# A change to a kernel

A Trainium2 kernel in raw Bass. Each change is traced through the code before it is run; then its result is given, and at the end why.

## The inputs

From the reference program:

~~~python
kernel_name = 'mk_gnn_preln_d1_gnn_r32_5dee34'
~~~

The reference program's inputs, by name, type and shape:

~~~text
x: float32 [625, 768]
src: int32 [20000]
dst: int32 [20000]
L0_gnn_W1s: float32 [768, 768]
L0_gnn_b1s: float32 [768]
L0_gnn_W1d: float32 [768, 768]
L0_gnn_b1d: float32 [768]
L0_gnn_attn1: float32 [8, 96]
L0_gnn_ln1_w: float32 [768]
L0_gnn_ln1_b: float32 [768]
L0_gnn_Wos: float32 [768, 768]
L0_gnn_bos: float32 [768]
L0_gnn_Wod: float32 [768, 768]
L0_gnn_bod: float32 [768]
L0_gnn_attno: float32 [1, 768]
L0_gnn_lno_w: float32 [768]
L0_gnn_lno_b: float32 [768]
~~~

## The kernel

This version passes the check below. Parts that the changes do not touch are left out, as marked.

~~~python
import concourse.bass as bass
from concourse import mybir
from contextlib import ExitStack
P = 128
N = 625
NB = 5
NP = NB * P
D = 768
H = 8
HD = D // H
KC = D // P
E = 20000
TE = 125
TU = E // TE
QJ = 4
Q = TU // QJ
LO = 32
UN = 9
GI = 3
UI = 2 * UN
HA = 2
LU = 6
LG = 3
T = 162
assert T * P >= E + NB * (P - 1) and T % UI == 0
UK = T // UN
CH = 16
TC = 11
TP = CH * TC
L = TC * P
FW = D + H
EPS = 1e-5
SLOPE = 0.2
BIG = 1e30
BANK = 512
PIECES = [(0, 512, 0, BANK), (512, 682, 5 * BANK, 171), (682, FW, 7 * BANK, FW - 682)]
for c0, c1, at, step in PIECES:
    assert all((at + b * step) // BANK == (at + b * step + c1 - c0 - 1) // BANK for b in range(NB))
CHUNK = 4
CE = E // CHUNK
CTU = TU // CHUNK
UR = 8
UE = 4
UP = 8
PT = TU // NB
QG = 8
# ... lines 47 to 50 left out
ALU = mybir.AluOpType
ACT = mybir.ActivationFunctionType
AX = mybir.AxisListType
PROJ = [("T", 0), ("T", 1), ("D", 0), ("T", 2), ("D", 1), ("T", 3), ("D", 2), ("T", 4),
        ("D", 3), ("D", 4), ("F", 0), ("F", 1), ("F", 2), ("F", 3), ("F", 4)]
PART = {("D", 4): 0, ("F", 0): 1, ("F", 1): 2, ("F", 2): 3, ("F", 3): 4}
def live(s, back, n=T):
    return not isinstance(s, int) or 0 <= s - back < n
def tiles(eng, body, lag=0, n=T, un=UN, first=0):
    if first == 0:
        for s in range(un):
            body(s, s, 0)
    with eng.Fori(max(first // un, 1), n // un) as k:
        for j in range(un):
            body(k * un + j, j, k)
    for s in range(n, n + lag):
        body(s, s % un, s // un)
def gnn_program(nc, x, src, dst, W1s, b1s, W1d, b1d, attn1, ln1_w, ln1_b,
                Wos, bos, Wod, bod, attno, lno_w, lno_b, out):
    ctx = ExitStack()
    with ctx:
        def sb(name, shape, dt):
            return ctx.enter_context(nc.sbuf_tensor(name, shape, dt))
        def sem(name):
            return ctx.enter_context(nc.semaphore(name))
        tables = [nc.dram_tensor(f"fs_table{l}", (NP, FW), f32, kind="Internal").ap() for l in range(2)]
        dl_rows = nc.dram_tensor("dl_rows", (T, P), bf16, kind="Internal").ap()
        R1 = sb("R1", [P, T * P // 2], f32)
        onehotT = R1[:, :].bitcast(bf16)
        dst_row = [R1[0:TE, c * CE:(c + 1) * CE].bitcast(i32) for c in range(2)]
        GW, YW = UN * FW, 3 * FW + 3 * P
        R2W = max(GW + YW + 2 * L, TU * LO + Q * TE + 2 * Q * LO)
        R2 = sb("R2", [P, R2W], f32)
        G = [R2[:, i * FW:(i + 1) * FW] for i in range(UN)]
        Y = [R2[:, GW + i * D:GW + (i + 1) * D] for i in range(3)]
        WG = [R2[:, GW + i * FW:GW + (i + 1) * FW] for i in range(3)]
        oh_agg = [R2[:, GW + 3 * FW + i * P:GW + 3 * FW + (i + 1) * P] for i in range(3)]
        reset_f = R2[:, R2W - 2 * L:R2W - L]
        reset_b = R2[:, R2W - L:R2W]
        LT, FWD, BWD = (R2[:, i * L:(i + 1) * L] for i in range(3))
        assert 3 * L <= GW
        agg_v = [R2[:, i * D:(i + 1) * D] for i in range(3)]
        agg_e = [R2[:, (3 + i) * D:(4 + i) * D] for i in range(3)]
        lnw_row, lnb_row = (R2[:, (6 + i) * D:(7 + i) * D] for i in range(2))
        OH = R2[0:TE, 0:TU * LO // 2].bitcast(bf16).rearrange("p (t l) -> p t l", l=LO)
        OL = R2[0:TE, TU * LO // 2:TU * LO].bitcast(bf16).rearrange("p (t l) -> p t l", l=LO)
        OHT = R2[:, TU * LO:TU * LO + Q * TE].rearrange("p (q e) -> p q e", e=TE)
        raw = R2[0:80, TU * LO:TU * LO + 4 * TE].bitcast(i32).rearrange("q (v p) -> q v p", p=TE)
        rawf = R2[0:80, TU * LO + 4 * TE:TU * LO + 8 * TE].rearrange("q (v p) -> q v p", p=TE)
        CT = R2[:, TU * LO + Q * TE:TU * LO + Q * TE + Q * LO]
        TAB = R2[:, TU * LO + Q * TE + Q * LO:TU * LO + Q * TE + 2 * Q * LO]
        sel = [R2[0:TE, i * QJ * QG * LO:(i + 1) * QJ * QG * LO] for i in range(2)]
        perm_l = [[R2[0:TE, i * P // 2:(i + 1) * P // 2].bitcast(f16) for i in range(u, u + 3)]
                  for u in range(0, 3 * UP, 3)]
        at = 3 * UP * P // 2
        perm_r = [R2[0:TE, at + i * T // 2:at + (i + 1) * T // 2].bitcast(f16) for i in range(UP)]
        assert at + UP * T // 2 <= TU * LO // 2
        h0 = sb("h0", [P, NB, D], f32)
        R3 = sb("R3", [P, KC * NP], f32)
        hT = R3[:, :].rearrange("p (k n) -> p k n", k=KC)
        logits = R3[:, 0:TP * H]
        ulog = R3[:, TP * H:2 * TP * H]
        assert 2 * TP * H <= KC * NP
        Wm = sb("Wm", [P, KC, D], f32)
        bias = [sb(f"bias{i}", [P, D], f32) for i in range(2)]
        attn_row = sb("attn_row", [P, D], f32)
        FD = [sb(f"FD{i}", [P, NB * FW], bf16) for i in range(3)]
        ftile = [sb(f"ftile{i}", [P, FW], f32) for i in range(2)]
        utmp = sb("utmp", [P, D], f32)
        QD = FW * NB // 2 // P
# ... lines 121 to 129 left out
        iota_p = sb("iota_p", [P, 1], f32)
# ... lines 131 to 136 left out
        M = sb("M", [P, 5, P], f32)
# ... lines 138 to 150 left out
        TM = sb("TM", [P, NB], f32)
# ... lines 152 to 175 left out
        ps = ctx.enter_context(nc.psum_tensor("ps", [P, 4096], f32))
# ... lines 177 to 183 left out
        s_x = sem("s_x")
        s_wk = [sem(f"s_wk{k}") for k in range(KC)]
        s_wu = sem("s_wu")
        s_rows = sem("s_rows")
        s_attn = sem("s_attn")
# ... lines 189 to 204 left out
        s_perm = sem("s_perm")
        s_scaled0 = sem("s_scaled0")
        s_scaled1 = sem("s_scaled1")
        s_permd = sem("s_permd")
        s_zero = sem("s_zero")
        s_sorted = sem("s_sorted")
        s_dlt = sem("s_dlt")
        s_dlte = sem("s_dlte")
        s_dlw = sem("s_dlw")
        s_dlb = sem("s_dlb")
        s_vrep = sem("s_vrep")
        s_vt = sem("s_vt")
        s_vs = sem("s_vs")
        s_vse = sem("s_vse")
        s_edges = sem("s_edges")
        s_h = sem("s_h")
        s_pp = sem("s_pp")
        s_pe = sem("s_pe")
        s_fb = sem("s_fb")
# ... lines 224 to 262 left out
        s_radd = sem("s_radd")
        s_elu = sem("s_elu")
# ... lines 265 to 274 left out
        wmat = [[W1d, W1s], [Wod, Wos]]
        lnv = [(ln1_w, ln1_b), (lno_w, lno_b)]
        def row(v):
            return v.rearrange("(a n) -> a n", a=1)
        @block.sync
        def _(sp):
            for v, e in enumerate((dst, src)):
                sp.dma_start(raw[:, 2 * v:2 * v + 2, :], e.rearrange("(a q p) -> q a p", a=2, p=TE)
                             ).then_inc(s_load, 16)
            def drow(c):
                sp.dma_start(dst_row[c % 2], row(dst)[:, c * CE:(c + 1) * CE].partition_broadcast(TE)
                             ).then_inc(s_drow[c % 2], 16)
            drow(0)
            for b in range(NB):
                n = min(P, N - b * P)
                if n < P:
                    sp.wait_ge(s_zero, 1)
                sp.dma_start(h0[0:n, b, :], x[b * P:b * P + n, :]).then_inc(s_x, 16)
            drow(1)
            for c in range(2, CHUNK):
                sp.wait_ge(s_rank, (c - 1) * CTU)
                drow(c)
            def table_out(layer):
                for b in range(NB):
                    u = NB + b
                    sp.wait_ge(s_fu, layer * 2 * NB + u + 1)
                    sp.dma_start(tables[layer][b * P:(b + 1) * P, :], ftile[u % 2][:, :]).then_inc(s_tw[u % 2], 16)
            table_out(0)
            sp.wait_ge(s_dlte, 2)
            sp.dma_start(dl_rows[0:P, :], dlT[:, 0, :]).then_inc(s_dlw, 16)
            sp.dma_start(dl_rows[P:T, :], dlT[0:T - P, 1, :]).then_inc(s_dlw, 16)
            sp.wait_ge(s_dlw, 32)
            sp.dma_start(onehotT, dl_rows.rearrange("(a t) p -> a (t p)", a=1).partition_broadcast(P)
                         ).then_inc(s_dlb, 16)
            table_out(1)
            sp.wait_ge(s_pp, 2 * len(PROJ))
            for b in range(NB):
                n = min(P, N - b * P)
                sp.dma_start(Wm[0:n, b, :], x[b * P:b * P + n, :]).then_inc(s_x, 16)
            for b in range(NB):
                n = min(P, N - b * P)
                sp.wait_ge(s_res, b + 1)
                sp.dma_start(out[b * P:b * P + n, :], h0[0:n, b, :]).then_inc(s_out, 16)
            sp.wait_ge(s_out, NB * 16)
        @block.gpsimd
        def _(pool):
            def iota(o, pattern, base, mult):
                pool.iota(o, pattern, base=base, channel_multiplier=mult,
                          allow_small_or_imprecise_dtypes=True).then_inc(s_const, 1)
            iota(diff[:, :], [[1, P]], 0, -1)
            iota(iota_t[:, :], [[1, T + UN]], 0, 0)
            iota(iota_p[:, :], [[0, 1]], 0, 1)
            iota(ci[:, 0, :], [[1, P]], 0, 0)
            iota(pi[:, 0:1], [[0, 1]], 0, 1)
            pool.memset(h0[:, NB - 1, :], 0.0).then_inc(s_zero, 1)
            def permute(c):
                def step(t, j, k):
                    pool.wait_ge(s_perm, t + 1)
                    if live(t, UP, TU):
                        pool.wait_ge(s_permd, t - UP + 1)
                    pool.tensor_tensor(perm_l[j][2], perm_l[j][0], dcol1[:, bass.ds(t, 1)].to_broadcast([TE, P]),
                                       ALU.mult).then_inc(s_scaled1, 1)
                tiles(pool, step, n=(c + 1) * PT, un=UP, first=c * PT)
            def project(layer):
                parts = [[PART[PROJ[i + 1]] for i in range(PROJ.index(("DF"[u // NB], u % NB)) + 1)
                          if i + 1 < len(PROJ) and PROJ[i + 1] in PART
                          and (u == 0 or i > PROJ.index(("DF"[(u - 1) // NB], (u - 1) % NB)))]
                         for u in range(2 * NB)]
                pool.wait_ge(s_rows, (layer + 1) * 48)
                pool.wait_ge(s_attn, layer + 1)
                for u in range(2 * NB):
                    n, f, b = layer * 2 * NB + u, ftile[u % 2], u % NB
                    i = PROJ.index(("DF"[u // NB], b))
                    for part in parts[u] if layer == 0 else []:
                        permute(part)
                    pool.wait_ge(s_pe, layer * len(PROJ) + i + 1)
                    pool.tensor_tensor(f[:, 0:D], f[:, 0:D], bias[u // NB][:, :], ALU.add).then_inc(s_fb, 1)
                    pool.wait_ge(s_fb, n + 1)
                    if n:
                        pool.wait_ge(s_fu, n)
                    pool.tensor_tensor(utmp[:, :], f[:, 0:D], attn_row[:, :], ALU.mult).then_inc(s_um, 1)
                    if u < NB:
                        m, o = layer * NB + b + 1, b * FW
                        pool.wait_ge(s_hi, m)
                        pool.tensor_tensor(f[:, :], f[:, :], FD[0][:, o:o + FW], ALU.subtract).then_inc(s_r1, 1)
                        pool.wait_ge(s_mid, m)
                        pool.tensor_tensor(FD[2][:, o:o + FW], f[:, :], FD[1][:, o:o + FW], ALU.subtract).then_inc(s_fd, 1)
            def gather(layer, phase):
# ... lines 363 to 366 left out
                pool.tensor_copy(edge_ix[:, 0:GI], srcs[:, 0:GI]).then_inc(s_ix, 1)
                def step(s, j, k):
                    if j % GI == 0:
                        pool.wait_ge(s_ix, turn * (T // GI + 1) + k * (UI // GI) + j // GI + 1)
                        if phase == 0:
                            pool.wait_ge(s_zc, layer * T + s + GI)
                        elif live(s + GI - 1, UN):
                            pool.wait_ge(used, before + s + GI - UN)
                        at = (j + GI) % UI
                        pool.tensor_copy(edge_ix[:, at:at + GI], srcs[:, bass.ds(s + GI, GI)]).then_inc(s_ix, 1)
                    pool.indirect_dma_start(G[j % UN], None, tables[layer],
                                            bass.IndirectOffsetOnAxis(ap=edge_ix[:, j:j + 1], axis=0),
                                            compute_op=(ALU.add, ALU.bypass)[phase]
                                            ).then_inc((s_gs, s_ga)[phase][j % UN], 16)
                tiles(pool, step, un=UI)
            for layer in range(2):
                project(layer)
                if layer == 0:
                    pool.wait_ge(s_edges, 1)
                else:
                    pool.wait_ge(s_ln, 2)
                pool.wait_ge(s_tw[0], (layer + 1) * 32)
                pool.wait_ge(s_tw[1], (layer + 1) * 48)
                gather(layer, 0)
                pool.wait_ge(s_exd, layer + 1)
                gather(layer, 1)
                if layer == 0:
                    pool.wait_ge(s_less, 1)
                    for b in range(NB):
                        pool.wait_ge(s_relu, b + 1)
                        pool.tensor_tensor(h0[:, b, :], h0[:, b, :], agg_v[b % 3], ALU.add).then_inc(s_radd, 1)
                else:
                    pool.wait_ge(s_x, 2 * NB * 16)
                    for b in range(NB):
                        n = min(P, N - b * P)
                        pool.wait_ge(s_fin, b + 1)
                        pool.tensor_tensor(h0[0:n, b, :], h0[0:n, b, :], Wm[0:n, b, :], ALU.add).then_inc(s_res, 1)
        @block.scalar
        def _(act):
            def weights(layer):
                for i in range(2):
                    for k in range(KC):
                        if i:
                            act.wait_ge(s_wu, (2 * layer + i - 1) * KC + k + 1)
                        act.dma_start(Wm[:, k, :], wmat[layer][i][k * P:(k + 1) * P, :]).then_inc(s_wk[k], 16)
                    yield
            def small_rows(layer):
                for i in range(2):
                    act.dma_start(bias[i][:, :], row(bvec[layer][i]).partition_broadcast(P)).then_inc(s_rows, 16)
                act.dma_start(attn_row[:, :], row(attn_in[layer]).partition_broadcast(P)).then_inc(s_rows, 16)
                act.wait_ge(s_rows, (layer + 1) * 48)
                act.activation(attn_row[:, :], attn_row[:, :], ACT.Copy, scale=1.0 - SLOPE).then_inc(s_attn, 1)
            def project(layer, loads):
                def post(u):
                    n, f, b = layer * 2 * NB + u, ftile[u % 2], u % NB
                    act.wait_ge(s_um, n + 1)
                    heads = H if layer == 0 else 1
                    w = D // heads
                    for h in range(heads):
                        last = act.activation(utmp[:, h * w:(h + 1) * w], utmp[:, h * w:(h + 1) * w], ACT.Copy,
                                              scale=SLOPE / (1.0 - SLOPE), accum_out=f[:, D + h:D + h + 1])
                    if heads < H:
                        last = act.activation(f[:, D + heads:FW], ones[:, heads:H], ACT.Copy)
                    last.then_inc(s_fu, 1)
                    if u < NB:
                        o = b * FW
                        act.wait_ge(s_fu, n + 1)
                        act.activation(FD[0][:, o:o + FW], f[:, :], ACT.Copy).then_inc(s_hi, 1)
                        act.wait_ge(s_r1, layer * NB + b + 1)
                        act.activation(FD[1][:, o:o + FW], f[:, :], ACT.Copy).then_inc(s_mid, 1)
                u, waiting = 0, None
                for i, (kind, b) in enumerate(PROJ):
                    if layer == 0 and PROJ[min(i + 1, len(PROJ) - 1)] in PART:
                        if waiting is not None:
                            post(waiting)
                            waiting = None
                        permute(PART[PROJ[i + 1]])
                    act.wait_ge(s_pp, layer * len(PROJ) + i + 1)
                    if kind == "T":
                        act.activation(hT[:, :, b * P:(b + 1) * P], slot[i % 2].rearrange("p (k n) -> p k n", n=P),
                                       ACT.Copy).then_inc(s_pe, 1)
                        continue
                    if 2 <= u < NB + 2:
                        act.wait_ge(s_fd, layer * NB + u - 2 + 1)
                    elif u >= NB + 2:
                        act.wait_ge(s_tw[u % 2], (layer * (2 + u % 2) + (u - 2 - NB) // 2 + 1) * 16)
                    act.activation(ftile[u % 2][:, 0:D], slot[i % 2], ACT.Copy).then_inc(s_pe, 1)
                    if waiting is not None:
                        post(waiting)
                    waiting = u
                    u += 1
                    if u == NB:
                        next(loads)
                post(waiting)
            def permute(c):
                def step(t, j, k):
                    act.wait_ge(s_perm, t + 1)
                    if live(t, UP, TU):
                        act.wait_ge(s_permd, t - UP + 1)
                    act.activation(perm_l[j][1], perm_l[j][0], ACT.Copy,
                                   scale=scol[:, bass.ds(t, 1)]).then_inc(s_scaled0, 1)
                tiles(act, step, n=(c + 1) * PT, un=UP, first=c * PT)
            def scores(layer):
                def copy(s, j):
                    act.wait_ge(s_z, layer * T + s + 1)
                    if live(s, UN):
                        act.wait_ge(s_mul, layer * T + s - UN + 1)
                        act.wait_ge(s_u, layer * T + s - UN + 1)
                    act.activation(G[j], psz[j % 3], ACT.Copy).then_inc(s_zc, 1)
                def linear(s, j, k):
                    for i in range(j - LG + 1, j + 1):
                        act.wait_ge(s_gs[i], (layer * (T // UN) + k + 1) * 16)
                    rows = R2[:, (j - LG + 1) * FW:(j + 1) * FW].rearrange("p (t c) -> p t c", c=FW)
                    act.activation(ulog[:, bass.ds((s - LG + 1) * H, LG * H)].rearrange("p (t h) -> p t h", h=H),
                                   rows[:, :, D:FW], ACT.Copy).then_inc(s_u, LG)
                def heads(s, j):
                    act.wait_ge(s_yact, s + 1)
                    for h in range(H - HA, H):
                        y = Y[j % 3][:, h * HD:(h + 1) * HD]
                        last = act.activation(y, y, ACT.Copy, accum_out=logits[:, bass.ds(s * H + h, 1)])
                    last.then_inc(s_reda, 1)
                def step(s, j, k):
                    if live(s, 0):
                        copy(s, j)
                    if live(s, LU) and (j - LU) % UN % LG == LG - 1:
                        linear(s - LU, (j - LU) % UN, k - (j < LU))
                    if layer == 0 and live(s, LU + 1):
                        heads(s - LU - 1, (j - LU - 1) % UN)
                tiles(act, step, lag=LU + 1)
            def std_of(n):
                act.wait_ge(s_var, n + 1)
                act.activation(std[:, :], std[:, :], ACT.Sqrt).then_inc(s_std, 1)
                act.wait_ge(s_ln, n + 1)
# ... lines 500 to 506 left out
            for b in range(NB):
                act.activation(h0[:, b, :], h0[:, b, :], ACT.Relu, bias=nmr[:, b:b + 1],
                               scale=rstd[:, b:b + 1]).then_inc(s_h, 1)
            for layer in range(2):
                project(layer, loads)
                act.wait_ge(s_clear, layer + 1)
                scores(layer)
                if layer == 0:
                    loads = weights(1)
                    next(loads)
                    act.wait_ge(s_mul, T)
                    small_rows(1)
                    act.activation(h0[:, :, :], h0[:, :, :], ACT.Copy, bias=-1.0).then_inc(s_less, 1)
                act.wait_ge(s_m, layer + 1)
                act.activation(LT, LT, ACT.Exp).then_inc(s_ex, 1)
                if layer == 0:
                    def beside(s, j, k):
                        if live(s, 3):
                            act.wait_ge(s_agg, s - 2)
                        act.activation(WG[j % 3][:, D:FW], logits[:, bass.ds(s * H, H)], ACT.Copy).then_inc(s_wd, 1)
                    act.wait_ge(s_exd, 1)
                    tiles(act, beside)
                act.wait_ge(s_agg, (layer + 1) * T)
                for v, r in zip(lnv[layer], (lnw_row, lnb_row)):
                    act.dma_start(r, row(v).partition_broadcast(P)).then_inc(s_lnr, 16)
                act.wait_ge(s_rden, layer + 1)
                def sums(b):
                    if b >= 3:
                        act.wait_ge(s_elu, b - 2)
                    for c0, c1, at, step in PIECES:
                        last = act.activation(agg_v[b % 3][:, c0:min(c1, D)],
                                              ps[:, at + b * step:at + b * step + min(c1, D) - c0], ACT.Copy)
                    last.then_inc(s_sum, 1)
                if layer == 0:
                    for b in range(3):
                        sums(b)
                    for b in range(NB):
                        v = agg_v[b % 3]
                        act.wait_ge(s_div, b + 1)
                        act.activation(agg_e[b % 3], v, ACT.Exp).then_inc(s_exp, 1)
                        act.wait_ge(s_exp, b + 1)
                        act.activation(v, v, ACT.Relu).then_inc(s_relu, 1)
                        if b + 3 < NB:
                            sums(b + 3)
                else:
                    for b in range(NB):
                        if b >= 3:
                            act.wait_ge(s_elu, NB + b - 2)
                        for o, fn in ((agg_v[b % 3], ACT.Relu), (agg_e[b % 3], ACT.Exp)):
                            for c0, c1, at, step in PIECES:
                                last = act.activation(o[:, c0:min(c1, D)],
                                                      ps[:, at + b * step:at + b * step + min(c1, D) - c0], fn,
                                                      scale=rden[:, b, 0:1])
                        last.then_inc(s_sum, 1)
                std_of(layer + 1)
                for b in range(NB):
                    act.activation(h0[:, b, :], h0[:, b, :], ACT.Identity, bias=nmr[:, b:b + 1],
                                   scale=rstd[:, b:b + 1]).then_inc(s_nrm, 1)
        @block.vector
        def _(dve):
            own = [0]
            def link(ins):
                own[0] += 1
                ins.then_inc(s_dve, 1)
                dve.wait_ge(s_dve, own[0])
            def moments(b):
                dve.bn_stats(stats[:, b, 0, :], h0[:, b, 0:D // 2])
                link(dve.bn_stats(stats[:, b, 1, :], h0[:, b, D // 2:D]))
                link(dve.bn_aggr(mv[:, b, :], stats[:, b, :, :].rearrange("p a c -> p (a c)")))
            def norm(n):
                dve.tensor_scalar(std[:, :], mv[:, :, 1], EPS, None, ALU.add).then_inc(s_var, 1)
                dve.wait_ge(s_std, n + 1)
                link(dve.reciprocal(rstd[:, :], std[:, :]))
                dve.scalar_tensor_tensor(nmr[:, :], mv[:, :, 0], -1.0, rstd[:, :], ALU.mult, ALU.mult).then_inc(s_ln, 1)
# ... lines 581 to 586 left out
            dve.wait_ge(s_const, 5)
            dve.tensor_scalar(ident[:, :], diff[:, :], 0.0, None, ALU.is_equal)
            dve.tensor_scalar(identb[:, :], diff[:, :], 0.0, None, ALU.is_equal)
            dve.tensor_scalar(ltmask[:, :], diff[:, :], 0.0, None, ALU.is_lt)
            dve.tensor_scalar(shift_up[:, :], diff[:, :], float(H), None, ALU.is_equal)
            dve.tensor_scalar(shift_dn[:, :], diff[:, :], float(-H), None, ALU.is_equal)
            dve.tensor_copy(iota_h[:, :], iota_t[:, :])
            for m in (ci, pi):
# ... lines 595 to 618 left out
            for o, part in ((OH, 0), (OL, 1)):
                dve.tensor_tensor(o, hif[:, part, :].unsqueeze(2).to_broadcast([TE, TU, LO]),
                                  iota_t[0:TE, 0:LO].unsqueeze(1).to_broadcast([TE, TU, LO]),
                                  ALU.is_equal).then_inc(s_oh, 1)
            def ranks(c):
                def rank_of(t, j):
                    if j % 2 == 0 and live(t, UE, TU):
                        dve.wait_ge(s_rank, t - UE + 2)
                    dve.scalar_tensor_tensor(eqj[:, j % UE, :], dst_row[c % 2][:, bass.ds((t - c * CTU) * TE, TE)],
                                             dcol[:, bass.ds(t, 1)], ltmask[0:TE, 0:TE], ALU.is_equal, ALU.mult,
                                             accum_out=rank[:, bass.ds(t, 1)]).then_inc(s_rank, 1)
# ... lines 630 to 675 left out
            def select(g):
                w, tt = QG * QJ * LO, slice(g * QG * QJ, (g + 1) * QG * QJ)
                dve.wait_ge(s_look, g + 1)
                dve.tensor_tensor(sel[g % 2], ps[0:TE, w * (g % 4):w * (g % 4 + 1)],
                                  OL[:, tt, :].rearrange("p t l -> p (t l)"), ALU.mult).then_inc(s_sel, 1)
                dve.wait_ge(s_sel, g + 1)
                link(dve.tensor_reduce(pos[:, tt], sel[g % 2].rearrange("p (t l) -> p t l", l=LO), AX.X, ALU.add))
# ... lines 683 to 700 left out
            def permute(t, j, k):
                if live(t, UP, TU):
                    dve.wait_ge(s_permd, t - UP + 1)
                dve.tensor_scalar(perm_l[j][0], iota_h[0:TE, 0:P], hif[:, 0, bass.ds(t, 1)], None, ALU.is_equal)
                dve.tensor_scalar(perm_r[j], iota_h[0:TE, 0:T], hif[:, 1, bass.ds(t, 1)], None,
                                  ALU.is_equal).then_inc(s_perm, 1)
            tiles(dve, permute, n=TU, un=UP)
            dve.wait_ge(s_permd, TU)
# ... lines 709 to 711 left out
            dve.tensor_scalar(dloc_i[:, 0, :], vcol[:, 0:T], -1.0, None, ALU.add)
            link(dve.tensor_scalar(dloc[:, :], vcol[:, 0:T], 0.0, -1000.0, ALU.is_equal, ALU.mult))
            link(dve.tensor_scalar(dloc_i[:, 1, :], dloc_i[:, 0, :], P - 1, None, ALU.bitwise_and))
            link(dve.tensor_tensor(dloc[:, :], dloc[:, :], dloc_i[:, 1, :], ALU.add))
# ... lines 716 to 727 left out
            link(dve.tensor_tensor(reset_b[:, L - 1:L], LT[:, L - 1:L], ps[:, 257:258], ALU.not_equal))
            dve.tensor_scalar(reset_f, reset_f, -BIG, None, ALU.mult)
            link(dve.tensor_scalar(reset_b, reset_b, -BIG, None, ALU.mult))
            dve.tensor_reduce(ends[:, 0:1], reset_f, AX.X, ALU.add)
            dve.tensor_reduce(ends[:, 1:2], reset_b, AX.X, ALU.add).then_inc(s_vs, 1)
            dve.wait_ge(s_vse, 2)
            for i in range(2):
                link(dve.tensor_copy(rows[:, i, :].rearrange("a (h c) -> a c h", h=H),
                                     ps[0:1, i * P:(i + 1) * P].rearrange("a (c h) -> a c h", h=H)))
            dve.wait_ge(s_dlb, 16)
            for c in range(4):
                w = T * P // 4
                last = dve.tensor_scalar(onehotT[:, c * w:(c + 1) * w], onehotT[:, c * w:(c + 1) * w],
                                         iota_p[:, 0:1], None, ALU.is_equal)
            last.then_inc(s_edges, 1)
            def scores(layer):
                def step(s, j, k):
                    dve.wait_ge(s_gs[j], (layer * (T // UN) + k + 1) * 16)
                    if live(s, 3):
                        dve.wait_ge(s_mul, layer * T + s - 2)
                        if layer == 0:
                            dve.wait_ge(s_reda, s - 2)
                    if layer:
                        dve.scalar_tensor_tensor(Y[j % 3], G[j][:, 0:D], 0.0, attn_row[:, :], ALU.max, ALU.mult,
                                                 accum_out=logits[:, bass.ds(s * H, 1)]).then_inc(s_mul, 1)
                        return
                    own_heads = H - HA
                    c = own_heads * HD
                    dve.scalar_tensor_tensor(Y[j % 3][:, c:D], G[j][:, c:D], 0.0, attn_row[:, c:D],
                                             ALU.max, ALU.mult).then_inc(s_yact, 1)
                    if j == 0 and live(s, 1):
                        dve.wait_ge(s_kept, k)
                    for h in range(own_heads):
                        w = slice(h * HD, (h + 1) * HD)
                        last = dve.scalar_tensor_tensor(Y[j % 3][:, w], G[j][:, w], 0.0, attn_row[:, w], ALU.max,
                                                        ALU.mult, accum_out=head_sums[:, j, h:h + 1])
                    last.then_inc(s_mul, 1)
                    if j == UN - 1:
                        dve.wait_ge(s_mul, s + 1)
                        dve.tensor_copy(logits[:, bass.ds(k * UN * H, UN * H)].rearrange("p (t h) -> p t h", h=H)[
                            :, :, 0:own_heads], head_sums[:, :, :]).then_inc(s_kept, 1)
                tiles(dve, step)
            def softmax(layer):
                dve.wait_ge(s_u, (layer + 1) * T)
                dve.wait_ge(s_mul, (layer + 1) * T)
                if layer == 0:
                    dve.wait_ge(s_kept, UK)
                    dve.wait_ge(s_reda, T)
                dve.tensor_tensor(*(m.rearrange(f"p ({o} h) -> p c a h", c=CH, h=H) for m, o in
                                    ((BWD, "a c"), (logits, "c a"), (ulog, "c a"))), ALU.add).then_inc(s_lg, 1)
                dve.wait_ge(s_lt, layer + 1)
                link(dve.tensor_copy(LT, ps_lt))
                dve.tensor_tensor_scan(FWD, reset_f, LT, -BIG, ALU.add, ALU.max)
                dve.tensor_tensor_scan(BWD[:, ::-1], reset_b[:, ::-1], LT[:, ::-1], -BIG, ALU.add,
                                       ALU.max).then_inc(s_en, 1)
                dve.wait_ge(s_er, layer + 1)
                for i in range(2):
                    link(dve.tensor_copy(rows[:, 2 + i, :].rearrange("a (h c) -> a c h", h=H),
                                         ps[0:1, i * P:(i + 1) * P].rearrange("a (c h) -> a c h", h=H)))
                dve.tensor_tensor_scan(carry_row[:, 0, 1:P + 1], rows[:, 0, :], rows[:, 2, :], -BIG, ALU.add, ALU.max)
                link(dve.tensor_tensor_scan(carry_row[:, 1, 0:P][:, ::-1], rows[:, 1, ::-1], rows[:, 3, ::-1], -BIG,
                                            ALU.add, ALU.max))
                for i in range(2):
                    last = dve.tensor_copy(rows[:, 2 + i, :].rearrange("a (c h) -> a c h", h=H),
                                           carry_row[:, i, i:i + P].rearrange("a (h c) -> a c h", h=H))
                last.then_inc(s_cr, 1)
                dve.wait_ge(s_ca, layer + 1)
                link(dve.tensor_copy(carry[:, :], ps[:, 256:258]))
                dve.tensor_tensor_scan(FWD, reset_f, LT, carry[:, 0:1], ALU.add, ALU.max)
                link(dve.tensor_tensor_scan(BWD[:, ::-1], reset_b[:, ::-1], LT[:, ::-1], carry[:, 1:2], ALU.add,
                                            ALU.max))
                link(dve.tensor_tensor(FWD, FWD, BWD, ALU.max))
                dve.tensor_tensor(LT, LT, FWD, ALU.subtract).then_inc(s_m, 1)
                dve.wait_ge(s_et, layer + 1)
                dve.tensor_copy(logits.rearrange("p (c a h) -> p a c h", c=CH, h=H),
                                ps_lt.rearrange("p (a c h) -> p a c h", c=CH, h=H)).then_inc(s_exd, 1)
                dve.wait_ge(s_exd, layer + 1)
            def aggregate(layer):
                def step(s, j, k):
                    if live(s, 3):
                        dve.wait_ge(s_agg, layer * T + s - 2)
                    if layer == 0:
                        dve.tensor_scalar(oh_agg[j % 3], iota_t[:, 0:P], dloc[:, bass.ds(s, 1)], None,
                                          ALU.is_equal).then_inc(s_oha, 1)
                        dve.wait_ge(s_ga[j], (k + 1) * 16)
                        dve.tensor_tensor(WG[j % 3][:, 0:D].rearrange("p (h d) -> p h d", h=H),
                                          G[j][:, 0:D].rearrange("p (h d) -> p h d", h=H),
                                          logits[:, bass.ds(s * H, H)].unsqueeze(2).to_broadcast([P, H, HD]),
                                          ALU.mult).then_inc(s_wg, 1)
                    else:
                        dve.tensor_scalar(oh_agg[j % 3], iota_t[:, 0:P], dloc[:, bass.ds(s, 1)],
                                          logits[:, bass.ds(s * H, 1)], ALU.is_equal, ALU.mult).then_inc(s_oha, 1)
                tiles(dve, step)
            def finish(layer):
                dve.wait_ge(s_agg, (layer + 1) * T)
                c0, c1, at, step = PIECES[-1]
                sums = ps[:, at:at + NB * step].rearrange("p (b c) -> p b c", b=NB)
                dens = sums[:, :, D - c0:FW - c0] if layer == 0 else sums[:, :, D + 1 - c0:FW - c0]
                link(dve.tensor_scalar(rden[:, :, 0:H - layer], dens, 1e-30, None, ALU.max))
                dve.reciprocal(rden[:, :, 0:H - layer], rden[:, :, 0:H - layer]).then_inc(s_rden, 1)
                for i in range(NB + 2):
                    if layer == 0 and i < NB:
                        v = agg_v[i % 3].rearrange("p (h d) -> p h d", h=H)
                        dve.wait_ge(s_sum, i + 1)
                        dve.tensor_tensor(v, v, rden[:, i, :].unsqueeze(2).to_broadcast([P, H, HD]),
                                          ALU.mult).then_inc(s_div, 1)
                    if i < 2:
                        continue
                    b = i - 2
                    if layer == 0:
                        dve.wait_ge(s_exp, b + 1)
                        dve.wait_ge(s_radd, b + 1)
                        v = h0[:, b, :]
                    else:
                        dve.wait_ge(s_sum, NB + b + 1)
                        v = agg_v[b % 3]
                        link(dve.tensor_scalar(v, v, -1.0, None, ALU.add))
                    dve.scalar_tensor_tensor(h0[:, b, :], agg_e[b % 3], 1.0, v, ALU.min, ALU.add).then_inc(s_elu, 1)
                    dve.wait_ge(s_elu, layer * NB + b + 1)
                    moments(b)
                norm(layer + 1)
                dve.wait_ge(s_lnr, (layer + 1) * 32)
                for b in range(NB):
                    dve.wait_ge(s_nrm, layer * NB + b + 1)
                    link(dve.tensor_tensor(h0[:, b, :], h0[:, b, :], lnw_row, ALU.mult))
                    if layer == 0:
                        dve.tensor_tensor(h0[:, b, :], h0[:, b, :], lnb_row, ALU.add).then_inc(s_h, 1)
                    else:
                        dve.tensor_tensor(h0[:, b, :], h0[:, b, :], lnb_row, ALU.add).then_inc(s_fin, 1)
            for layer in range(2):
                dve.wait_ge(s_pp, (layer + 1) * len(PROJ))
                if layer == 0:
                    dve.memset(logits[:, T * H:TP * H], 0.0)
                    dve.memset(ulog[:, T * H:TP * H], 0.0).then_inc(s_clear, 1)
                else:
                    dve.memset(R3[:, 0:2 * TP * H], 0.0).then_inc(s_clear, 1)
                dve.wait_ge(s_clear, layer + 1)
# ... lines 865 to 869 left out
        def _(pe):
# ... lines 871 to 904 left out
            def project(layer):
                for i, (kind, b) in enumerate(PROJ):
                    if layer == 0 and (kind, b) in PART:
                        permute(PART[kind, b])
                    n = layer * len(PROJ) + i
                    if n >= 2:
                        pe.wait_ge(s_pe, n - 1)
                    o = slot[i % 2]
                    if kind == "T":
                        pe.wait_ge(s_h, layer * NB + b + 1)
                        for k in range(KC):
                            last = pe.transpose(o[:, k * P:(k + 1) * P], h0[:, b, k * P:(k + 1) * P], ident[:, :])
                    else:
                        pe.wait_ge(s_pe, layer * len(PROJ) + PROJ.index(("T", b)) + 1)
                        v = 2 * layer + (kind == "F")
                        for k in range(KC):
                            pe.wait_ge(s_wk[k], (v + 1) * 16)
                            for c0, c1 in ((0, 512), (512, D)):
                                last = pe.matmul(o[:, c0:c1], hT[:, k, b * P:(b + 1) * P], Wm[:, k, c0:c1],
                                                 start=k == 0, stop=k == KC - 1)
                            if b == NB - 1 and k < KC - 1:
                                last.then_inc(s_wu, 1)
                    last.then_inc(s_pp, 1)
                    if kind != "T" and b == NB - 1:
                        pe.wait_ge(s_pp, n + 1)
                        pe.sem_inc(s_wu, 1)
            turn = [None]
            def block_of(j, k):
                if j == 0:
                    turn[0] = pe.value_load(packed[0:1, bass.ds(k, 1)])
                b = turn[0] // 8 ** j % 8
                return nc.s_assert_within(b, 0, NB - 1, skip_runtime_bounds_check_because="it counts the block ends, "
                                          "of which there are NB - 1 before the last, that a tile lies beyond")
            def scores(layer):
                def step(s, j, k):
                    b = block_of(j, k)
                    if live(s, 3):
                        pe.wait_ge(s_zc, layer * T + s - 2)
                    for part in range(3):
                        for c0, c1 in ((0, 512), (512, FW)):
                            last = pe.matmul(psz[j % 3][:, c0:c1], onehotT[:, bass.ds(s * P, P)],
                                             FD[part][:, bass.ds(b * FW + c0, c1 - c0)],
                                             start=part == 0, stop=part == 2)
                    last.then_inc(s_z, 1)
                tiles(pe, step)
            def softmax(layer):
                pe.wait_ge(s_lg, layer + 1)
                for a in range(TC):
                    last = pe.transpose(ps_lt[:, a * P:(a + 1) * P], BWD[:, a * P:(a + 1) * P], ident[:, :])
                last.then_inc(s_lt, 1)
                pe.wait_ge(s_en, layer + 1)
                pe.transpose(ps[0:1, 0:P], FWD[:, L - 1:L], ident[:, :])
                pe.transpose(ps[0:1, P:2 * P], BWD[:, 0:1], ident[:, :]).then_inc(s_er, 1)
                pe.wait_ge(s_cr, layer + 1)
                pe.transpose(ps[:, 256:257], rows[:, 2, :], ident[0:1, 0:1])
                pe.transpose(ps[:, 257:258], rows[:, 3, :], ident[0:1, 0:1]).then_inc(s_ca, 1)
                pe.wait_ge(s_ex, layer + 1)
                for a in range(TC):
                    last = pe.transpose(ps_lt[:, a * P:(a + 1) * P], LT[:, a * P:(a + 1) * P], ident[:, :])
                last.then_inc(s_et, 1)
            def aggregate(layer):
                pe.wait_ge(s_exd, layer + 1)
                for b in range(8):
                    pe.matmul(ps[:, b * 512:(b + 1) * 512], zeros[:, 0:P], zeros[:, :], start=True, stop=True,
                              skip_group_check=True)
                def step(s, j, k):
                    b = block_of(j, k)
                    pe.wait_ge(s_oha, layer * T + s + 1)
                    if layer == 0:
                        pe.wait_ge(s_wg, s + 1)
                        pe.wait_ge(s_wd, s + 1)
                        rhs = WG[j % 3]
                    else:
                        pe.wait_ge(s_ga[j], (UK + k + 1) * 16)
                        rhs = G[j]
                    for c0, c1, at, step in PIECES:
                        last = pe.matmul(ps[:, bass.ds(b * step + at, c1 - c0)], oh_agg[j % 3], rhs[:, c0:c1],
                                         start=False, stop=False, skip_group_check=True)
                    last.then_inc(s_agg, 1)
                tiles(pe, step)
            def permute(c):
                if c == 0:
                    pe.wait_ge(s_sel, Q // QG)
                    pe.matmul(ps[:, 512:1024], zeros[:, 0:P], zeros[:, :], start=True, stop=True,
                              skip_group_check=True)
                def step(t, j, k):
                    pe.wait_ge(s_scaled0, t + 1)
                    pe.wait_ge(s_scaled1, t + 1)
                    for v in range(2):
                        last = pe.matmul(ps_perm[:, v * T:(v + 1) * T], perm_l[j][1 + v], perm_r[j], start=False,
                                         stop=False, skip_group_check=True)
                    last.then_inc(s_permd, 1)
                tiles(pe, step, n=(c + 1) * PT, un=UP, first=c * PT)
            pe.wait_ge(s_sel, Q // QG - 1)
            project(0)
# ... lines 1000 to 1003 left out
                last = pe.transpose(ps_lt[:, a * P:(a + 1) * P], BWD[:, a * P:(a + 1) * P], ident[:, :])
            last.then_inc(s_vt, 1)
            pe.wait_ge(s_vs, 1)
            pe.matmul(ps[:, 256:257], shift_up[:, :], LT[:, L - 1:L], start=True, stop=True)
            pe.matmul(ps[:, 257:258], shift_dn[:, :], LT[:, 0:1], start=True, stop=True).then_inc(s_vse, 1)
            pe.wait_ge(s_dlte, 2)
            pe.wait_ge(s_vs, 2)
            pe.transpose(ps[0:1, 0:P], ends[:, 0:1], ident[:, :])
            pe.transpose(ps[0:1, P:2 * P], ends[:, 1:2], ident[:, :]).then_inc(s_vse, 1)
            pe.wait_ge(s_edges, 1)
            for layer in range(2):
                if layer:
                    project(1)
                pe.wait_ge(s_fd, (layer + 1) * NB)
                pe.wait_ge(s_pe, (layer + 1) * len(PROJ))
                scores(layer)
                softmax(layer)
                aggregate(layer)
INS = ["x", "src", "dst", "L0_gnn_W1s", "L0_gnn_b1s", "L0_gnn_W1d", "L0_gnn_b1d", "L0_gnn_attn1",
       "L0_gnn_ln1_w", "L0_gnn_ln1_b", "L0_gnn_Wos", "L0_gnn_bos", "L0_gnn_Wod", "L0_gnn_bod",
       "L0_gnn_attno", "L0_gnn_lno_w", "L0_gnn_lno_b"]
def kernel(**inputs):
# ... lines 1026 to 1030 left out
    for name in INS:
        a = np.ascontiguousarray(inputs[name])
        arrays[f"in_{name}"] = a
        args.append(nc.dram_tensor(f"in_{name}", a.shape, mybir.dt.from_np(a.dtype), kind="ExternalInput").ap())
    args.append(nc.dram_tensor("out_0", (N, D), f32, kind="ExternalOutput").ap())
# ... lines 1036 to 1039 left out
~~~

## The check

Each version is built for the chip and then run in the instruction-level simulator with its race detector on. The run must end, and the outputs must be finite and agree with the reference within bounds. A version can fail by a data race, a semaphore race, a deadlock, NaN or inf, wrong values, a read of memory that it has not written, or a refusal by the build. The simulator fills memory that was never written with NaN and refuses most reads of bytes that still belong to an earlier tile.

## Change 1, to the kernel above

~~~diff
--- before.py
+++ after.py
@@ -16,6 +16,7 @@
 Q = TU // QJ
 LO = 32
 UN = 9
+PARTS = 3
 GI = 3
 UI = 2 * UN
 HA = 2
@@ -89,9 +90,11 @@
         reset_b = R2[:, R2W - L:R2W]
         LT, FWD, BWD = (R2[:, i * L:(i + 1) * L] for i in range(3))
         assert 3 * L <= GW
-        agg_v = [R2[:, i * D:(i + 1) * D] for i in range(3)]
-        agg_e = [R2[:, (3 + i) * D:(4 + i) * D] for i in range(3)]
-        lnw_row, lnb_row = (R2[:, (6 + i) * D:(7 + i) * D] for i in range(2))
+        agg_v = [R2[:, i * D:(i + 1) * D] for i in range(NB)]
+        agg_e = [R2[:, (NB + i) * D:(NB + 1 + i) * D] for i in range(3)]
+        lnw_row, lnb_row = (R2[:, (NB + 3 + i) * D:(NB + 4 + i) * D] for i in range(2))
+        Wn = R2[:, 0:KC * D].rearrange("p (k n) -> p k n", k=KC)
+        assert (NB + 5) * D <= R2W - 2 * L
         OH = R2[0:TE, 0:TU * LO // 2].bitcast(bf16).rearrange("p (t l) -> p t l", l=LO)
         OL = R2[0:TE, TU * LO // 2:TU * LO].bitcast(bf16).rearrange("p (t l) -> p t l", l=LO)
         OHT = R2[:, TU * LO:TU * LO + Q * TE].rearrange("p (q e) -> p q e", e=TE)
@@ -211,7 +214,8 @@
         s_dlt = sem("s_dlt")
         s_dlte = sem("s_dlte")
         s_dlw = sem("s_dlw")
-        s_dlb = sem("s_dlb")
+        s_dlb = [sem(f"s_dlb{c}") for c in range(PARTS)]
+        s_ohT = sem("s_ohT")
         s_vrep = sem("s_vrep")
         s_vt = sem("s_vt")
         s_vs = sem("s_vs")
@@ -304,8 +308,10 @@
             sp.dma_start(dl_rows[0:P, :], dlT[:, 0, :]).then_inc(s_dlw, 16)
             sp.dma_start(dl_rows[P:T, :], dlT[0:T - P, 1, :]).then_inc(s_dlw, 16)
             sp.wait_ge(s_dlw, 32)
-            sp.dma_start(onehotT, dl_rows.rearrange("(a t) p -> a (t p)", a=1).partition_broadcast(P)
-                         ).then_inc(s_dlb, 16)
+            for c in range(PARTS):
+                w = T * P // PARTS
+                sp.dma_start(onehotT[:, c * w:(c + 1) * w], dl_rows.rearrange("(a t) p -> a (t p)", a=1)[
+                    :, c * w:(c + 1) * w].partition_broadcast(P)).then_inc(s_dlb[c], 16)
             table_out(1)
             sp.wait_ge(s_pp, 2 * len(PROJ))
             for b in range(NB):
@@ -394,7 +400,7 @@
                     pool.wait_ge(s_less, 1)
                     for b in range(NB):
                         pool.wait_ge(s_relu, b + 1)
-                        pool.tensor_tensor(h0[:, b, :], h0[:, b, :], agg_v[b % 3], ALU.add).then_inc(s_radd, 1)
+                        pool.tensor_tensor(h0[:, b, :], h0[:, b, :], agg_v[b], ALU.add).then_inc(s_radd, 1)
                 else:
                     pool.wait_ge(s_x, 2 * NB * 16)
                     for b in range(NB):
@@ -406,9 +412,9 @@
             def weights(layer):
                 for i in range(2):
                     for k in range(KC):
-                        if i:
-                            act.wait_ge(s_wu, (2 * layer + i - 1) * KC + k + 1)
-                        act.dma_start(Wm[:, k, :], wmat[layer][i][k * P:(k + 1) * P, :]).then_inc(s_wk[k], 16)
+                        if i and layer == 0:
+                            act.wait_ge(s_wu, k + 1)
+                        act.dma_start((Wn if i and layer else Wm)[:, k, :], wmat[layer][i][k * P:(k + 1) * P, :]).then_inc(s_wk[k], 16)
                     yield
             def small_rows(layer):
                 for i in range(2):
@@ -455,7 +461,7 @@
                         post(waiting)
                     waiting = u
                     u += 1
-                    if u == NB:
+                    if u == NB and layer == 0:
                         next(loads)
                 post(waiting)
             def permute(c):
@@ -531,18 +537,18 @@
                     act.dma_start(r, row(v).partition_broadcast(P)).then_inc(s_lnr, 16)
                 act.wait_ge(s_rden, layer + 1)
                 def sums(b):
-                    if b >= 3:
-                        act.wait_ge(s_elu, b - 2)
                     for c0, c1, at, step in PIECES:
-                        last = act.activation(agg_v[b % 3][:, c0:min(c1, D)],
+                        last = act.activation(agg_v[b][:, c0:min(c1, D)],
                                               ps[:, at + b * step:at + b * step + min(c1, D) - c0], ACT.Copy)
                     last.then_inc(s_sum, 1)
                 if layer == 0:
                     for b in range(3):
                         sums(b)
                     for b in range(NB):
-                        v = agg_v[b % 3]
+                        v = agg_v[b]
                         act.wait_ge(s_div, b + 1)
+                        if b >= 3:
+                            act.wait_ge(s_elu, b - 2)
                         act.activation(agg_e[b % 3], v, ACT.Exp).then_inc(s_exp, 1)
                         act.wait_ge(s_exp, b + 1)
                         act.activation(v, v, ACT.Relu).then_inc(s_relu, 1)
@@ -552,7 +558,7 @@
                     for b in range(NB):
                         if b >= 3:
                             act.wait_ge(s_elu, NB + b - 2)
-                        for o, fn in ((agg_v[b % 3], ACT.Relu), (agg_e[b % 3], ACT.Exp)):
+                        for o, fn in ((agg_v[b], ACT.Relu), (agg_e[b % 3], ACT.Exp)):
                             for c0, c1, at, step in PIECES:
                                 last = act.activation(o[:, c0:min(c1, D)],
                                                       ps[:, at + b * step:at + b * step + min(c1, D) - c0], fn,
@@ -562,6 +568,8 @@
                 for b in range(NB):
                     act.activation(h0[:, b, :], h0[:, b, :], ACT.Identity, bias=nmr[:, b:b + 1],
                                    scale=rstd[:, b:b + 1]).then_inc(s_nrm, 1)
+                if layer == 0:
+                    next(loads)
         @block.vector
         def _(dve):
             own = [0]
@@ -734,12 +742,13 @@
             for i in range(2):
                 link(dve.tensor_copy(rows[:, i, :].rearrange("a (h c) -> a c h", h=H),
                                      ps[0:1, i * P:(i + 1) * P].rearrange("a (c h) -> a c h", h=H)))
-            dve.wait_ge(s_dlb, 16)
-            for c in range(4):
-                w = T * P // 4
-                last = dve.tensor_scalar(onehotT[:, c * w:(c + 1) * w], onehotT[:, c * w:(c + 1) * w],
-                                         iota_p[:, 0:1], None, ALU.is_equal)
-            last.then_inc(s_edges, 1)
+            def set_out(c):
+                w = T * P // PARTS
+                dve.wait_ge(s_dlb[c], 16)
+                dve.tensor_scalar(onehotT[:, c * w:(c + 1) * w], onehotT[:, c * w:(c + 1) * w],
+                                  iota_p[:, 0:1], None, ALU.is_equal).then_inc(s_ohT, 1)
+            dve.sem_inc(s_edges, 1)
+            set_out(0)
             def scores(layer):
                 def step(s, j, k):
                     dve.wait_ge(s_gs[j], (layer * (T // UN) + k + 1) * 16)
@@ -766,7 +775,10 @@
                         dve.wait_ge(s_mul, s + 1)
                         dve.tensor_copy(logits[:, bass.ds(k * UN * H, UN * H)].rearrange("p (t h) -> p t h", h=H)[
                             :, :, 0:own_heads], head_sums[:, :, :]).then_inc(s_kept, 1)
-                tiles(dve, step)
+                for c in range(PARTS):
+                    tiles(dve, step, n=(c + 1) * T // PARTS, first=c * T // PARTS)
+                    if layer == 0 and c + 1 < PARTS:
+                        set_out(c + 1)
             def softmax(layer):
                 dve.wait_ge(s_u, (layer + 1) * T)
                 dve.wait_ge(s_mul, (layer + 1) * T)
@@ -827,7 +839,7 @@
                 dve.reciprocal(rden[:, :, 0:H - layer], rden[:, :, 0:H - layer]).then_inc(s_rden, 1)
                 for i in range(NB + 2):
                     if layer == 0 and i < NB:
-                        v = agg_v[i % 3].rearrange("p (h d) -> p h d", h=H)
+                        v = agg_v[i].rearrange("p (h d) -> p h d", h=H)
                         dve.wait_ge(s_sum, i + 1)
                         dve.tensor_tensor(v, v, rden[:, i, :].unsqueeze(2).to_broadcast([P, H, HD]),
                                           ALU.mult).then_inc(s_div, 1)
@@ -840,7 +852,7 @@
                         v = h0[:, b, :]
                     else:
                         dve.wait_ge(s_sum, NB + b + 1)
-                        v = agg_v[b % 3]
+                        v = agg_v[b]
                         link(dve.tensor_scalar(v, v, -1.0, None, ALU.add))
                     dve.scalar_tensor_tensor(h0[:, b, :], agg_e[b % 3], 1.0, v, ALU.min, ALU.add).then_inc(s_elu, 1)
                     dve.wait_ge(s_elu, layer * NB + b + 1)
@@ -920,12 +932,13 @@
                         for k in range(KC):
                             pe.wait_ge(s_wk[k], (v + 1) * 16)
                             for c0, c1 in ((0, 512), (512, D)):
-                                last = pe.matmul(o[:, c0:c1], hT[:, k, b * P:(b + 1) * P], Wm[:, k, c0:c1],
+                                last = pe.matmul(o[:, c0:c1], hT[:, k, b * P:(b + 1) * P],
+                                                 (Wn if v == 3 else Wm)[:, k, c0:c1],
                                                  start=k == 0, stop=k == KC - 1)
-                            if b == NB - 1 and k < KC - 1:
+                            if v == 0 and b == NB - 1 and k < KC - 1:
                                 last.then_inc(s_wu, 1)
                     last.then_inc(s_pp, 1)
-                    if kind != "T" and b == NB - 1:
+                    if layer == 0 and (kind, b) == ("D", NB - 1):
                         pe.wait_ge(s_pp, n + 1)
                         pe.sem_inc(s_wu, 1)
             turn = [None]
@@ -946,7 +959,9 @@
                                              FD[part][:, bass.ds(b * FW + c0, c1 - c0)],
                                              start=part == 0, stop=part == 2)
                     last.then_inc(s_z, 1)
-                tiles(pe, step)
+                for c in range(PARTS):
+                    pe.wait_ge(s_ohT, c + 1)
+                    tiles(pe, step, n=(c + 1) * T // PARTS, first=c * T // PARTS)
             def softmax(layer):
                 pe.wait_ge(s_lg, layer + 1)
                 for a in range(TC):
@@ -1010,7 +1025,6 @@
             pe.wait_ge(s_vs, 2)
             pe.transpose(ps[0:1, 0:P], ends[:, 0:1], ident[:, :])
             pe.transpose(ps[0:1, P:2 * P], ends[:, 1:2], ident[:, :]).then_inc(s_vse, 1)
-            pe.wait_ge(s_edges, 1)
             for layer in range(2):
                 if layer:
                     project(1)
~~~

### Trace

1. The diff, hunk by hunk.
 - `PARTS = 3`.
 - `agg_v` grows to NB=5 slots of D; `agg_e`, `lnw_row` and `lnb_row` move up; `Wn` is an alias of R2[:, 0:KC*D] = columns 0..4608.
 - `s_dlb` becomes three semaphores; `s_ohT` is new.
 - The onehotT load is split into three DMAs.
 - Pool's residual add reads `agg_v[b]`.
 - `weights`: for layer 1, i=1 the load goes to Wn without a `s_wu` wait.
 - `project` on ACT: `next(loads)` only in layer 0; a new `next(loads)` after layer 0's norm activations.
 - `sums` loses its `s_elu` wait, which moves before the Exp.
 - DVE: `set_out(c)`; `s_edges` is raised by `dve.sem_inc`; scores run in parts.
 - PE: Wn for v == 3, `s_wu` only for v == 0, `s_ohT` waits, `s_edges` wait removed.

2. Layout. FW=776, UN=9, so GW=6984. agg_v covers 0..3840, agg_e 3840..6144, lnw 6144..6912, lnb 6912..7680. YW = 2328+384 = 2712, L=1408, so R2W ≥ 6984+2712+2816 = 12512. R2W-2L ≥ 9696 ≥ 10*768 = 7680, so the assert holds. lnb now spans the G/Y boundary at 6984, overlapping WG[0] (6984..7760). The old lnb ended at 6144. R2 does not grow.

3. Are lnw/lnb written while WG[0] is still read? ACT issues the row loads after `act.wait_ge(s_agg, (layer + 1) * T)`, so every aggregate matmul is complete. In layer 1 Y[0] was written in scores, earlier still. Closed by that wait.

4. Wn, columns 0..4608, holds agg_v (0..3840) and agg_e[0] (3840..4608). The layer 1, i=1 DMA is issued by `next(loads)` after the `s_nrm` activations of layer 0. What orders it after the readers of agg_v and agg_e? ACT has passed `std_of(1)`, which waits on `s_var` ≥ 2, incremented by DVE's `norm(1)`, after all `moments(b)`. Those follow `dve.wait_ge(s_elu, ...)` for b=0..4, so every read of agg_e has completed; Pool's reads of agg_v were awaited by `s_radd` ≥ b+1 before those. ACT's own Relu and Exp writes are awaited through `s_exp` and `s_relu` → `s_radd`. Wn does not touch lnw_row (6144 up), which DVE still reads. Closed by `act.wait_ge(s_var, n + 1)`.

5. Generator bookkeeping. `weights(1)`: first `next(loads)` in scores' aftermath loads Wm i=0; the second, at layer 0's end, loads Wn. Layer 0's loads: the start lies in left-out lines; `project(0)` at u==NB runs the second. That is unchanged. Layer 0's i=1 wait is `s_wu` ≥ k+1: v=0, b=4 increments for k=0..4, then `pe.sem_inc` after `s_pp` ≥ n+1 makes six. `("D", NB - 1)` matches. Since PE matmuls complete in order, k+1 means chunk k has been read.
 Before, layer 1's i=0 load in Wm waited on nothing from `s_wu`, since `if i` excluded it; it is ordered by ACT's `s_z`/scores waits after project 0. PE's scores matmuls follow the F matmuls. That still holds.

6. `s_wk[k]` counts. Values: v=0 →16, v=1→32, v=2→48, v=3→64. Wn's load of chunk k increments toward 64 while Wm's load of i=0 increments toward 48. Could both be in flight on one semaphore? The i=0 DMA is issued after scores(0); the Wn one at the end of layer 0. Does anything wait for the first to complete before the second is issued? Previously, the `s_wu` wait on v=2's matmuls, which themselves waited on `s_wk[k]` ≥ 48, gave that order. Now no printed line between `loads = weights(1); next(loads)` and the second `next(loads)` waits on `s_wk` ≥ 48. PE's wait `pe.wait_ge(s_wk[k], (v + 1) * 16)` with v=2 comes in project(1), at ("D", 0), after `s_h` ≥ 6 and transposes; `s_h` comes from DVE after `s_nrm`. So the Wn DMAs are issued roughly alongside those, and PE's wait for 48 happens with both the i=0 and Wn increments outstanding as far as any wait on `s_wk` goes.

7. Is it a semaphore race? The Trainium skill's DMA page says that with two in-flight DMAs sharing a semaphore, a wait for 16·(k+1) can pass before DMA k has landed, because the later DMA's early engine increments fill the count; it asks for one semaphore per in-flight slot. Here, s_wk[0] stands at 32; the Wm DMA adds 16 and the Wn DMA adds 16; PE waits for 48. As far as waits on `s_wk` go both may be in flight, though in time the first was issued long before (before aggregate), so the wait is met by the first in practice. Both are issued on the ACT queue, and completion is not FIFO per issuing engine. If nothing else orders the two, a checker that reasons on ordering would flag the wait 48 as satisfiable by different increments.

8. Could some other line order it? ACT after `next(loads)`: `small_rows(1)` waits `s_rows` ≥ 96, which counts other DMAs, later ones of the same ACT queue. `s_m`, `s_exd`, `s_agg`, `s_rden`, `s_div`, `s_var` come from DVE, PE or Pool work, none of which waits on `s_wk`. PE between scores(0) and aggregate(0) has no `s_wk` wait. Left-out lines 865-904 and 500-506 do not sit between these ACT instructions. So no wait on `s_wk` gives the ordering in the printed code. In the passing code all i=1 increments followed the v=2 waits through `s_wu`, so the pairing was safe there.

9. `set_out` and `s_edges`. `dve.sem_inc(s_edges, 1)` is a sequencer increment with earlier DVE instructions possibly in flight. Pool waits on `s_edges` before gather; it reads `srcs`, whose writes lie in left-out lines. Before it, DVE performed `link(...)` copies, which wait on `s_dve` for own completions; `dve` instructions before were linked or waited by `s_vse`, so DVE is drained at that point. Closed by `dve.wait_ge(s_dve, own[0])`.
 The DMA into onehotT overlaps dst_row, whose readers were DVE's ranks; `s_dlw` still follows them.

10. PE and parts. T/PARTS = 54 = 6·9, so `first // un` = 6, 12 and `n // un` = 6, 12, 18. `tiles` with first=0, n=54: static trip 0, Fori(1,6); then Fori(6,12), Fori(12,18). `live(s, 3)` in the static trip handles s<3. `k` continues, so `s_kept` ≥ k holds. `set_out(1)` waits `s_dlb[1]`, and PE waits `s_ohT` ≥ 2 before tile 54. DVE reaches set_out(1) after tile 53, which needs gathers of tiles ≤53 fed by `s_zc`, fed by PE's part 0. But Pool's step at j%GI==0 issues ahead: at s=51 it waits `s_zc` ≥ 54, supplied by part 0. ACT's `linear` lags and does not block copy of 53. No cycle: tile 53's copy needs `s_mul` 45 and `s_u` 45; linear at s=50 supplies up to 45. But Pool's index group at s=51 waits `s_zc` ≥ 54 for tiles 51..53 + prefetch of 54..56; tiles 51..53 are gathered after `s_ix`; fine. Closed.

11. `block_of` writes `turn[0]` per trip at j == 0; each new loop starts at j=0. `agg_v` aliases: sums(3) writes columns 2304..3072, inside dead G after `s_agg`. `agg_e[b % 3]` reuse is guarded by the moved `s_elu` wait. All close.

12. Forecast: data routes and space look sound; the one new weakness is `s_wk[k]`, where the Wn increments are no longer ordered behind PE's wait for 48, which any schedule leaves unordered. A semaphore race is the first failure expected.

Verdict before the run: it fails with a semaphore race (chance of passing: 14 in 100).

### Result

The version deadlocked.

~~~text
DeadlockException: Deadlock detected!
simulate(): machine quiescent with 12 timeline(s) still parked — deadlock:
  Core 0: ACT waits for PE, PE waits for DVE, DVE waits for ACT.
  The program has branches, so an instruction said to be still to come may never run.
  Core 0: ACT is stuck at I-2345 (RegisterAlu, just before kernel.py:481): s_z (Sem178) is 54 and must be >= 55. PE I-7169 (Matmult, kernel.py:958) would add 1, but comes 17 instructions after I-7121, where PE is stuck; 53 more instructions would add to it.
  Core 0: PE is stuck at I-7121 (RegisterMove, just before kernel.py:947): s_ohT (Sem140) is 1 and must be >= 2. DVE I-4369 (TensorScalarPtr, kernel.py:748) would add 1, but comes 39 instructions after I-4313, where DVE is stuck; 1 more instruction would add to it.
  Core 0: DVE is stuck at I-4313 (TensorScalarPtr, kernel.py:765): s_reda (Sem184) i
~~~

## Trying a fix

ACT waits in `copy(54)` for `s_z` 55; PE, before tile 54, waits for `s_ohT` 2, which `set_out(1)` raises; DVE waits on `s_reda`, where the message is cut. Recounted: ACT calls `heads(s - 7)` after `copy(s)`, so before `copy(54)` it has finished heads 0..46 and `s_reda` is 47. DVE's tile 50 asks for 48, yet `set_out(1)` stands after tile 53. The change's part boundary closes this circle, and tile 108 repeats it. `set_out` must precede the last four tiles; one whole trip of `UN` earlier keeps loop alignment and the three parts. Tile 44 needs only `heads(41)`, from ACT's step 48. Separately, both layer 1 loads share `s_wk[k]`. ACT must see 48 before the `Wn` load.

~~~diff
--- before.py
+++ after.py
@@ -415,4 +415,6 @@
                         if i and layer == 0:
                             act.wait_ge(s_wu, k + 1)
+                        if i and layer:
+                            act.wait_ge(s_wk[k], 48)
                         act.dma_start((Wn if i and layer else Wm)[:, k, :], wmat[layer][i][k * P:(k + 1) * P, :]).then_inc(s_wk[k], 16)
                     yield
@@ -777,5 +779,6 @@
                             :, :, 0:own_heads], head_sums[:, :, :]).then_inc(s_kept, 1)
                 for c in range(PARTS):
-                    tiles(dve, step, n=(c + 1) * T // PARTS, first=c * T // PARTS)
+                    tiles(dve, step, n=(c + 1) * T // PARTS - (UN if c + 1 < PARTS else 0),
+                          first=max(c * T // PARTS - UN, 0))
                     if layer == 0 and c + 1 < PARTS:
                         set_out(c + 1)
~~~

DVE now runs tiles 0..44, 45..98 and 99..161, with `set_out` between them, so `s_ohT` reaches 2 and 3 while ACT can still advance through tiles 53 and 107. Every tile still runs once. The wait for 48 orders the `Wn` increments after those that PE counts, and the `Wm` loads need nothing later from ACT. The remaining risk is an unordered access through left-out lines or the new aliases, which the deadlock may have hidden. Chance of passing: 80 in 100.

The patched version passed the check.

The run confirms that the deadlock is gone; the patched version was not run on a chip. The second hunk cures it and keeps the three parts, but each later `set_out` stands nine tiles earlier. The wait on `s_wk[k]` was not tested alone, and no run showed the race. "ACT must see 48 before the `Wn` load" is too strong: ACT's wait `s_rows` ≥ 96 in `small_rows(1)`, on later DMAs of the same queue and the same 16 engines, already comes after the `Wm` loads have landed.

## Why change 1 failed

The rule comes from the code: a wait hangs when the increment it needs stands, in program order, behind a wait that itself needs this engine's later work. Before the change `onehotT` was complete ahead of the loops, so PE's `scores` waited only on `s_zc`. A chip should hang too (not run). For `s_wk[k]`, an uncounted increment must be ordered after the wait or after the counted increments; `s_wu` gave that order.

The trace in hindsight. Step 10 went wrong. It asked whether DVE reaches `set_out(1)`, followed `s_zc`, `s_mul` and `s_u`, and wrote "No cycle", but never followed `dve.wait_ge(s_reda, s - 2)` to its source, `last.then_inc(s_reda, 1)` in `heads`, which runs seven tiles late, behind `copy`. It considered ACT's lag only for `linear`. Putting s = 50 in DVE's wait and s = 54 in ACT's `step` shows the loop on the printed lines.

Steps 6 to 8 forecast a semaphore race on `s_wk[k]`. The order is not missing in the printed code: ACT's wait `s_rows` ≥ 96 is on later DMAs of its queue over the same 16 engines, and by the Trainium skill's DMA page each engine's increment lands only after every earlier write from that engine; the page's warning is about sharing one semaphore between DMAs in flight. The failing run ended in `scores(0)`, before PE's wait for 48, and the patched version waits for 48 on ACT first. Step 12 named the wrong first failure.

To carry over. When a producer's next portion is moved behind part of a loop that other engines feed with a lag, run the boundary tile through each lagged stage of every engine, and test each wait at that tile against what the gate has let through.
